# Rescheduling of the batch-boundary iteration: normalisation and splitting of the next batch's x tiles, the q/k projections, and the rope, rounding and weight-split steps that follow them

A Trainium2 kernel in raw Bass, reviewed for correctness before it was run.

## The reference

~~~python
import numpy as np
import jax
import jax.numpy as jnp
def _softmax(x, axis=-1):
    return jax.nn.softmax(x, axis=axis)
def _gelu(x):
    return jax.nn.gelu(x, approximate=True)
def _silu(x):
    return jax.nn.silu(x)
def _sigmoid(x):
    return jax.nn.sigmoid(x)
def _layernorm(x, axis=-1, eps=1e-5):
    m = jnp.mean(x, axis=axis, keepdims=True)
    v = jnp.var(x, axis=axis, keepdims=True)
    return (x - m) / jnp.sqrt(v + eps)
def _scatter_add(tgt, idx, src, axis=0):
    return tgt.at[idx].add(src)
def _segment_sum(src, seg, n):
    return jax.ops.segment_sum(src, seg, n)
kernel_name = 'mk_conv_preact_d1_conv_nhwc768_04c878'
def setup_inputs(seed: int = 0):
    np.random.seed(seed)
    _w = jnp.asarray
    def _rec_inputs():
        import jax
        import jax.numpy as jnp
        _gk = jax.random.key(seed)
        x = -0.0001538 + 1 * jax.random.normal(jax.random.fold_in(_gk, 1), (8, 32, 32, 768), jnp.float32)
        return x
    x = _rec_inputs()
    def _L0_conv_setup():
        import jax, jax.numpy as jnp
        import numpy as np
        NUM_HEADS = 12
        DIM = 768
        HEAD_DIM = DIM // NUM_HEADS
        SCALE = HEAD_DIM ** (-0.5)
        def _rot_half(t):
            d = t.shape[-1] // 2
            return jnp.concatenate([-t[..., d:], t[..., :d]], axis=-1)
        def _apply_rope_cat(t, rope):
            sin, cos = jnp.split(rope, 2, axis=-1)
            return t * cos + _rot_half(t) * sin
        key = jax.random.key(seed)
        ks = jax.random.split(key, 6)
        B, H, W = (8, 32, 32)
        x = jax.random.normal(ks[0], (B, H, W, DIM), dtype=jnp.float32)
        rope = jax.random.normal(ks[1], (H * W, 2 * HEAD_DIM), dtype=jnp.float32)
        qkv_w = jax.random.normal(ks[2], (DIM, 3 * DIM), dtype=jnp.float32) * DIM ** (-0.5)
        qkv_b = jax.random.normal(ks[3], (3 * DIM,), dtype=jnp.float32) * 0.02
        proj_w = jax.random.normal(ks[4], (DIM, DIM), dtype=jnp.float32) * DIM ** (-0.5)
        proj_b = jax.random.normal(ks[5], (DIM,), dtype=jnp.float32) * 0.02
        return {'x': x, 'rope': rope, 'qkv_w': qkv_w, 'qkv_b': qkv_b, 'proj_w': proj_w, 'proj_b': proj_b}
    _L0_conv_all = _L0_conv_setup()
    _L0_conv_in = {k: v for k, v in _L0_conv_all.items() if k in ('rope', 'qkv_w', 'qkv_b', 'proj_w', 'proj_b', )}
    del _L0_conv_all
    return {
        "x": x,
        "L0_conv_rope": _L0_conv_in["rope"],
        "L0_conv_qkv_w": _L0_conv_in["qkv_w"],
        "L0_conv_qkv_b": _L0_conv_in["qkv_b"],
        "L0_conv_proj_w": _L0_conv_in["proj_w"],
        "L0_conv_proj_b": _L0_conv_in["proj_b"],
    }
def reference(x, L0_conv_rope, L0_conv_qkv_w, L0_conv_qkv_b, L0_conv_proj_w, L0_conv_proj_b):
    import jax
    import jax.numpy as jnp
    def _L0_conv_ref(x, rope, qkv_w, qkv_b, proj_w, proj_b):
        import jax, jax.numpy as jnp
        import numpy as np
        NUM_HEADS = 12
        DIM = 768
        HEAD_DIM = DIM // NUM_HEADS
        SCALE = HEAD_DIM ** (-0.5)
        def _rot_half(t):
            d = t.shape[-1] // 2
            return jnp.concatenate([-t[..., d:], t[..., :d]], axis=-1)
        def _apply_rope_cat(t, rope):
            sin, cos = jnp.split(rope, 2, axis=-1)
            return t * cos + _rot_half(t) * sin
        B, H, W, C = x.shape
        N = H * W
        nh, hd = (NUM_HEADS, HEAD_DIM)
        qkv = jnp.einsum('bnc,cd->bnd', x.reshape(B, N, C), qkv_w) + qkv_b
        qkv = qkv.reshape(B, N, 3, nh, hd).transpose(2, 0, 3, 1, 4)
        q, k, v = (qkv[0], qkv[1], qkv[2])
        q = _apply_rope_cat(q, rope)
        k = _apply_rope_cat(k, rope)
        attn = jnp.einsum('bhqd,bhkd->bhqk', q * SCALE, k)
        attn = jax.nn.softmax(attn, axis=-1)
        out = jnp.einsum('bhqk,bhkd->bhqd', attn, v)
        out = out.transpose(0, 2, 1, 3).reshape(B, H, W, C)
        return jnp.einsum('bhwc,cd->bhwd', out, proj_w) + proj_b
    def _gn(v, G=32, eps=1e-5):
        B_, H_, W_, C_ = v.shape
        g = v.reshape(B_, H_, W_, G, C_ // G)
        m = jnp.mean(g, axis=(1, 2, 4), keepdims=True)
        s = jnp.var(g, axis=(1, 2, 4), keepdims=True)
        return ((g - m) / jnp.sqrt(s + eps)).reshape(v.shape)
    def _ln_c(v, eps=1e-6):
        m = jnp.mean(v, axis=-1, keepdims=True)
        s = jnp.var(v, axis=-1, keepdims=True)
        return (v - m) / jnp.sqrt(s + eps)
    def _ln_t(v, eps=1e-5):
        m = jnp.mean(v, axis=-1, keepdims=True)
        s = jnp.var(v, axis=-1, keepdims=True)
        return (v - m) / jnp.sqrt(s + eps)
    def _to_tokens(v):
        B_, H_, W_, C_ = v.shape
        return v.reshape(B_, H_ * W_, C_)
    def _from_tokens(t, like):
        return t.reshape(like.shape)
    x = x + _L0_conv_ref(_gn(x), L0_conv_rope, L0_conv_qkv_w, L0_conv_qkv_b, L0_conv_proj_w, L0_conv_proj_b)
    return x
_drawn_inputs = setup_inputs
def setup_inputs(seed=0):
    import zlib
    import numpy as np
    out = dict(_drawn_inputs(seed))
    spreads = {}
    factors = {'L0_conv_proj_b': 2.98}
    for name, (base, spread) in spreads.items():
        noise = np.random.default_rng([zlib.crc32(name.encode()), seed]).standard_normal(out[name].shape)
        drawn = base * np.exp(spread * noise) if base else spread * noise
        out[name] = jnp.asarray(drawn.astype(out[name].dtype))
    for name, factor in factors.items():
        out[name] = (out[name] * factor).astype(out[name].dtype)
    return out
~~~

## The kernel before

This version passed the check below.

Parts that the change does not touch are left out, as marked.

~~~python
from contextlib import ExitStack
import concourse.bass as bass
from concourse import mybir
B, N, C, H = 8, 1024, 768, 12
D = C // H
P = 128
CT = C // P
PAIRS = H // 2
GROUP = C // 32
GROUP_P = GROUP // CT
Q = 512
KT = N // P
STEPS = 2 * 2 * (KT // 2)
UNITS = 4
EPS = 1e-5
SCALE = float(D) ** -0.5
WSLOTS = PAIRS + 2
PROD = 3 * CT
MID, PRE, LAST, FINAL = "mid", "pre", "last", "final"
X_JOBS = [("tr", 1), ("q", 0), ("q", 1), ("k", 0), ("k", 1), ("v", 0), ("v", 1), ("tr", 0)]
X_FIRST = 7
V_PLAN = {8: ([("v", 0, 2)], [("v", 0, 3)]), 9: ([("v", 0, 4)], [("v", 0, 4)]), 10: ([("v", 0, 5)], []),
          11: ([("v", 1, 4)], [("v", 1, 3)]), 12: ([("v", 1, 3)], [("v", 1, 3)]),
          13: ([("v", 1, 3)], [("v", 1, 2)])}
MID_PLAN = {0: ([], [("q", 0, 8)]), 1: ([("q", 0, 5)], [("q", 0, 5)]),
            2: ([("q", 1, 5)], [("q", 1, 5)]), 3: ([("q", 1, 4)], [("q", 1, 4)]),
            4: ([("k", 0, 5)], [("k", 0, 5)]), 5: ([("k", 0, 4)], [("k", 0, 4)]),
            6: ([("k", 1, 6)], [("k", 1, 6)]), 7: ([("k", 1, 6)], []),
            **V_PLAN}
LAST_PLAN = {**MID_PLAN, 0: ([], [("q", 0, 6)]), 1: ([("q", 0, 3)], [("q", 0, 3)]),
             2: ([("q", 0, 3)], [("q", 0, 3)]), 3: ([("q", 1, 9)], [("q", 1, 9)])}
X_PLAN = {MID: MID_PLAN, PRE: MID_PLAN, LAST: LAST_PLAN, FINAL: {}}
EVAC_MID = {1: ("q", 0), 3: ("q", 1), 5: ("k", 0), 7: ("k", 1), 10: ("v", 0), 13: ("v", 1)}
EVAC_LAST = {2: ("q", 0), **{s: job for s, job in EVAC_MID.items() if s > 1}}
EVAC = {MID: EVAC_MID, PRE: EVAC_MID, LAST: EVAC_LAST, FINAL: {}}
NORM = {MID: {}, PRE: {14: (0, 1)}, LAST: {0: (2, 3), 1: (4,), 2: (5,)}, FINAL: {}}
SPLIT = {**NORM, PRE: {15: (0, 1)}}
def mx(head, half, i, nxt=False):
    return [("max", head, half, i, nxt)]
Y_PLAN = {
    0: ([], mx(0, 1, 2), mx(0, 1, 3), []),
    1: (mx(0, 1, 4), mx(0, 1, 5), mx(0, 1, 6), []),
    2: (mx(0, 1, 7), [("row", 0, 1, False)], [], [("sum", -1)]),
    3: (mx(1, 0, 0), mx(1, 0, 1), mx(1, 0, 2), []),
    4: (mx(1, 0, 3), mx(1, 0, 4), mx(1, 0, 5), []),
    5: (mx(1, 0, 6), mx(1, 0, 7), [("row", 1, 0, False)], []),
    6: ([("sum", 0)], [], mx(1, 1, 0), mx(1, 1, 1)),
    7: (mx(1, 1, 2), mx(1, 1, 3), [], []),
    8: (mx(1, 1, 4), mx(1, 1, 5), mx(1, 1, 6), []),
    9: (mx(1, 1, 7), [("row", 1, 1, False)], [], []),
    10: ([], [("sum", 1)], [], []),
    11: ([], [], mx(0, 0, 0, True), []),
    12: (mx(0, 0, 1, True), mx(0, 0, 2, True), mx(0, 0, 3, True), [("sum", 2)]),
    13: (mx(0, 0, 4, True), mx(0, 0, 5, True), mx(0, 0, 6, True), []),
    14: (mx(0, 0, 7, True), [("row", 0, 0, True)], [], []),
    15: (mx(0, 1, 0, True), [], mx(0, 1, 1, True), []),
}
Y_FIRST = 11
def y_plan(kind):
    keep = lambda jobs: [j for j in jobs if kind != FINAL or j[-1] is not True]
    return [tuple(keep(jobs) for jobs in Y_PLAN.get(s, ([], [], [], []))) for s in range(STEPS)]
def y_index(kind):
    order = [j for places in y_plan(kind) for jobs in places for j in jobs]
    return {j: n for n, j in enumerate(order)}
Y_JOBS = len(y_index(MID))
Y_LAST = len(y_index(FINAL))
ROW_0 = y_index(MID)[("row", 0, 0, True)]
POOL_SETUP, DVE_SETUP = 6, 8
def ahead(eng, *values):
    for value in values:
        if not isinstance(value, int):
            eng.to_reg(value)
    return values
def each_iteration(eng, body):
    with eng.Fori(0, B - 1) as b:
        with eng.Fori(0, PAIRS - 2) as p:
            body(b * PAIRS + p, b, p, MID)
        body(b * PAIRS + (PAIRS - 2), b, PAIRS - 2, PRE)
        body(b * PAIRS + (PAIRS - 1), b, PAIRS - 1, LAST)
    with eng.Fori(0, PAIRS - 1) as p:
        body(p + (B - 1) * PAIRS, B - 1, p, MID)
    body(B * PAIRS - 1, B - 1, PAIRS - 1, FINAL)
def phase1(nc, xT, wqkv, bqkv, ropeT, od, rd):
    fp32, f32r = mybir.dt.float32, mybir.dt.float32r
    ALU, ACT, AX = mybir.AluOpType, mybir.ActivationFunctionType, mybir.AxisListType
    x_v = xT.rearrange("b (p t) n -> b t p n", t=CT)
    w_v = wqkv.rearrange("s o (p t) n -> s o p (t n)", t=CT)
    with ExitStack() as ctx:
        def sb(name, shape, dt=fp32):
            return ctx.enter_context(nc.sbuf_tensor(name, shape, dt))
        def ps(name, shape):
            return ctx.enter_context(nc.psum_tensor(name, shape, fp32))
        def sem(name):
            return ctx.enter_context(nc.semaphore(name))
# ... lines 95 to 167 left out
        def x_tile(b, t):
            if isinstance(b, int) and b == 0:
                return [raw["q"][:], raw["k"][:], raw["v"][:], rot[:], recip_b[:], xs[:, 0, :]][t]
            return xs[:, t % 2, :]
        def x_count(it, job):
            return it * len(X_JOBS) + X_FIRST + X_JOBS.index(job) + 1
        def y_count(it, n):
            return it * Y_JOBS + Y_FIRST + n + 1
        def w_job(it, o):
            return it * 3 + {"k": 4, "v": 5, "q": 6}[o]
        def x_taken(it, job):
            return x_count(it, job) + 1
        def y_taken(it, n):
            return y_count(it, n) + 1
        W_BUF = {"q": 0, "k": 1, "v": 0}
        block = ctx.enter_context(nc.Block())
        @block.sync
        def _(sp):
            def load_w(job, slot, o):
                job, slot = ahead(sp, job, slot)
                if not (isinstance(job, int) and job == 0):
                    sp.wait_ge(wlo_done, job)
                sp.dma_start(w_raw[:], w_v[bass.ds(slot, 1), "qkv".index(o)]).then_inc(w_load, 16)
            def load_norm_tile(b, t, stats_done=None):
                b, split = ahead(sp, b, b * CT + (t - 1))
                if stats_done is not None:
                    sp.wait_ge(xst_done, *ahead(sp, stats_done))
                if t >= 2:
                    sp.wait_ge(xlo_done, split)
                sp.dma_start(xs[:, t % 2, :], x_v[bass.ds(b, 1), t]).then_inc(xn_load[t % 2], 16)
            def rotate(e, o):
                taken, used = ahead(sp, x_taken(e - 1, (o, 1)), e * 2 + "qk".index(o))
                sp.wait_ge(x_free, taken)
                if not (isinstance(used, int) and used == 0):
                    sp.wait_ge(add_done, used)
                for to, src in ((0, 32), (32, 0), (64, 96), (96, 64)):
# ... lines 204 to 212 left out
            def sums_to_columns(it, h, taken):
                lo_rows, taken = ahead(sp, it * 4 + (3 if h == 0 else 1), taken)
                sp.wait_ge(lorow_done, lo_rows)
                sp.wait_ge(y_free, taken)
                sp.dma_start(cols[:, 0, :], rows[0:1, :]).then_inc(cols_load, 16)
                sp.dma_start(cols[:, 1, :], rows[D:D + 1, :]).then_inc(cols_load, 16)
            def spread_reciprocals(it, h):
                recips, stored, outputs = ahead(sp, it * 2 + (2 if h == 0 else 1),
                                                it * 32 + (32 if h == 0 else 16), it * 32 + 16)
                sp.wait_ge(recip_done, recips)
                sp.dma_start(rd.rearrange("(p j) -> p j", j=KT), cols_inv[:]).then_inc(rd_store, 16)
                sp.wait_ge(rd_store, stored)
                if h == 0:
                    sp.wait_ge(od_store, outputs)
                sp.dma_start(recip_b[h * D:h * D + D, :],
                             rd.rearrange("(o n) -> o n", o=1).to_broadcast([D, N])).then_inc(rb_load, 16)
            def store_output(it, h):
                slot, outputs = ahead(sp, it + 1 if h == 0 else it, it * 2 + (3 if h == 0 else 2))
                sp.wait_ge(out_done, outputs)
                sp.dma_start(od[bass.ds(slot, 1), h * D:h * D + D, :],
                             recip_b[h * D:h * D + D, :]).then_inc(od_store, 16)
            def load_first(t):
                sp.dma_start(x_tile(0, t), x_v[0, t]).then_inc(x0_load[t], 16)
            for t in range(CT // 2):
                load_first(t)
            for h in range(2):
                sp.dma_start(sin2[h * D:h * D + D, :], ropeT[0:D, :]).then_inc(consts_dma, 16)
                sp.dma_start(cos2[h * D:h * D + D, :], ropeT[D:2 * D, :]).then_inc(consts_dma, 16)
            sp.dma_start(bias[:].rearrange("p a o -> p (a o)"), bqkv).then_inc(consts_dma, 16)
            load_w(0, 0, "q")
            for t in range(CT // 2, CT):
                load_first(t)
            load_w(1, 0, "k")
            load_w(2, 0, "v")
            rotate(0, "q")
            rotate(0, "k")
            spread(2, 0, "q", "k")
            load_w(3, 1, "q")
            def body(it, b, p, kind):
                e = it + 1
                nxt = kind != FINAL
                Y = y_index(kind)
                slot = (p + 1) % PAIRS if kind == LAST else p + 1
                old, split = ahead(sp, it * STEPS + 1, it * 2 + 2)
                sp.wait_ge(st_done, old)
                spread(split, 1, "q", "k")
                if kind == LAST:
                    load_norm_tile(b + 1, 4)
                elif nxt and not (isinstance(b, int) and b == B - 1):
                    used, normed, nb = ahead(sp, it + CT, b * CT + CT, b + 1)
                    sp.wait_ge(xst_done, used)
                    sp.wait_ge(xlo_done, normed)
                    sp.dma_start(xs[:, 0, :], x_v[bass.ds(nb, 1), bass.ds(p, 1)]).then_inc(xst_load, 16)
                if nxt:
                    load_w(w_job(it, "k"), slot, "k")
                if kind == LAST:
                    load_norm_tile(b + 1, 5)
                if kind == PRE:
                    used, nb = ahead(sp, it + (CT + 1), b + 1)
                    sp.wait_ge(xst_done, used)
                    sp.dma_start(xs[:, 0, :], x_v[bass.ds(nb, 1), CT - 1]).then_inc(xst_load, 16)
                sums_to_columns(it, 1, y_taken(it, Y[("sum", -1)]))
                if nxt:
                    load_w(w_job(it, "v"), slot, "v")
                    rotate(e, "q")
                spread_reciprocals(it, 1)
                if nxt:
                    load_w(w_job(it, "q"), p + 2, "q")
                    rotate(e, "k")
                store_output(it, 1)
                if nxt:
                    old, split = ahead(sp, it * STEPS + (STEPS // 2 + 1), e * 2 + 1)
                    sp.wait_ge(st_done, old)
                    spread(split, 0, "q")
                    spread(*ahead(sp, e * 2 + 2), 0, "k")
                if kind == PRE:
                    load_norm_tile(b + 1, 1, it + (CT + 2))
                    load_norm_tile(b + 1, 0)
                sums_to_columns(it, 0, y_taken(it, Y[("sum", 1)]))
                spread_reciprocals(it, 0)
                if kind == PRE:
                    load_norm_tile(b + 1, 2)
                    load_norm_tile(b + 1, 3)
                store_output(it, 0)
            each_iteration(sp, body)
            it = B * PAIRS
            sums_to_columns(it, 1, y_taken(it - 1, Y_LAST))
            spread_reciprocals(it, 1)
            store_output(it, 1)
            sp.wait_ge(od_store, it * 32 + 16)
        @block.gpsimd
        def _(pool):
            g = nc.gpsimd
            g.memset(ident[:], 0.0).then_inc(pool_setup, 1)
# ... lines 307 to 319 left out
            g.affine_select(out=gv, in_=gv, compare_op=ALU.is_ge, fill=0.0, base=GROUP_P - 1,
                            pattern=[[GROUP_P, P // GROUP_P], [0, GROUP_P]],
                            channel_multiplier=-1).then_inc(pool_setup, 1)
            def split_w(job, o, free):
                pool.wait_ge(whi_done, job + 1)
                if free is not None:
                    pool.wait_ge(x_done, free)
                g.tensor_tensor(w_lo[:, W_BUF[o], :], w_raw[:], w_hi[:, W_BUF[o], :],
# ... lines 328 to 332 left out
            def add_up(it, s, Y):
# ... lines 334 to 337 left out
                if r == 1:
                    pool.wait_ge(fold_done, it * 4 + u + 1)
                    g.tensor_tensor(acc[:], p_hi[:, 0], p_hi[:, 1], ALU.add).then_inc(acc_done, 1)
                else:
                    pool.wait_ge(acc_done, it * 12 + 3 * u + r + 2)
                    g.tensor_tensor(acc[:], acc[:], p_hi[:, r], ALU.add).then_inc(acc_done, 1)
                if r == 3:
                    pool.wait_ge(acc_done, it * 12 + 3 * u + 6)
                    pool.wait_ge(y_done, y_count(it, Y[("sum", u - 1)]))
                    g.tensor_tensor(acc_sum[:], acc[:, 0], acc[:, 1], ALU.add).then_inc(fold_done, 1)
            def normalise(it, h, folds=None):
                if h == 1:
                    pool.wait_ge(fold_done, folds)
                pool.wait_ge(rb_load, it * 32 + (32 if h == 0 else 16))
                pool.wait_ge(u_free, it * 4 + (3 if h == 0 else 1))
                part = slice(h * D, h * D + D)
                g.tensor_tensor(recip_b[part, :], numer[part, :], recip_b[part, :],
                                ALU.mult).then_inc(out_done, 1)
                if h == 1:
                    pool.wait_ge(out_done, it * 2 + 2)
            def group_rstd(b):
                pool.wait_ge(gn_dve, b * 5 + 5)
                g.tensor_tensor(rstd[:], gvar[:], minus_half[:], ALU.pow).then_inc(gn_pool, 1)
            split_w(0, "q", None)
            group_rstd(0)
            split_w(1, "k", None)
            split_w(2, "v", 2)
            rope(0, "q")
            rope(0, "k")
            split_w(3, "q", 6)
            def body(it, b, p, kind):
                Y = y_index(kind)
                nxt = kind != FINAL
                for s in range(STEPS):
                    if nxt and s == 8:
                        rope(it + 1, "k")
                    if s + 1 < STEPS:
                        add_up(it, s + 1, Y)
                    if nxt and s == 2:
                        split_w(w_job(it, "k"), "k", it * 8 + 4)
                    if kind == PRE and s == 12:
                        group_rstd(b + 1)
                    if nxt and s == 5:
                        rope(it + 1, "q")
                    if s == 6:
                        normalise(it, 1, it * 4 + 3)
                    if nxt and s == 4:
                        split_w(w_job(it, "v"), "v", x_count(it, ("q", 1)))
                    if s == 14:
                        normalise(it, 0)
                    if nxt and s == 14:
                        split_w(w_job(it, "q"), "q", x_count(it, ("v", 1)))
            each_iteration(pool, body)
            normalise(B * PAIRS, 1, B * PAIRS * 4 + 1)
        @block.scalar
        def _(act):
            a = nc.scalar
            def split_w(job, o, free):
                act.wait_ge(w_load, job * 16 + 16)
                if free is not None:
                    act.wait_ge(x_done, free)
                a.copy(w_hi[:, W_BUF[o], :], w_raw[:]).then_inc(whi_done, 1)
            def exps(it, s):
                u, r = divmod(s, 4)
                act.wait_ge(st_done, it * STEPS + s + 2)
                act.wait_ge(pv_done, it * STEPS + s + 1)
                act.wait_ge(acc_done, it * 12 + 3 * u + max(r, 1))
                a.activation(p_hi[:, r], st[:, s % 2], ACT.Exp, scale=SCALE).then_inc(hi_done, 1)
                a.activation(st[:, s % 2], st[:, s % 2], ACT.Exp, scale=SCALE).then_inc(exp_done, 1)
            def evacuate(e, count, o, half):
                act.wait_ge(bias_done, e + 1)
                if o != "v" and half == 0 and not (isinstance(e, int) and e == 0):
                    act.wait_ge(qklo_done, e * 2 + ("qk".index(o) - 1))
                act.wait_ge(x_done, count)
                n = "qkv".index(o)
                a.activation(raw[o][:, half * Q:half * Q + Q], bx[:], ACT.Identity,
                             bias=bias_now[:, n:n + 1]).then_inc(x_free, 1)
            def round_qk(e, o):
                n = "qk".index(o)
                act.wait_ge(add_done, e * 2 + n + 1)
                if not (isinstance(e, int) and e == 0):
                    act.wait_ge(set_load[1], e * 96)
                a.copy(hi[o][:], raw[o][:]).then_inc(qkhi_done, 1)
            def v_hi(e, h, count, free):
                act.wait_ge(x_done, count)
                if free is not None:
                    act.wait_ge(pv_done, free)
                a.copy(vs[h][:, :, D:2 * D], bx[:].rearrange("p (t d) -> p t d", d=D)).then_inc(vhi_done, 1)
# ... lines 426 to 428 left out
            def hi_sum_row(it, u, count):
                act.wait_ge(y_done, count)
                if u == 0:
                    act.wait_ge(cols_load, it * 64 + 32)
                elif u == 2:
                    act.wait_ge(cols_load, it * 64 + 64)
                half = u % 2
                a.copy(rows[0:1, half * Q:half * Q + Q], by[0:1, :]).then_inc(y_free, 1)
            def unit_out(it, u):
# ... lines 438 to 440 left out
                if u == 0:
                    act.wait_ge(cols_load, it * 64 + 32)
                elif u == 2:
                    act.wait_ge(cols_load, it * 64 + 64)
                half = u % 2
# ... lines 446 to 448 left out
                a.copy(xn_hi[:, t, :], x_tile(b, t)).then_inc(xhi_done, 1)
            def round_tiles(b, s, kind):
                for t in SPLIT[kind].get(s, ()):
                    round_x(b + 1, t)
            split_w(0, "q", None)
            for t in range(CT):
                round_x(0, t)
            split_w(1, "k", None)
            act.wait_ge(consts_dma, 80)
            act.wait_ge(dve_setup, DVE_SETUP)
            act.wait_ge(pool_setup, POOL_SETUP)
            evacuate(0, 1, "q", 0)
            evacuate(0, 2, "q", 1)
            split_w(2, "v", 2)
            evacuate(0, 3, "k", 0)
            evacuate(0, 4, "k", 1)
            round_qk(0, "q")
            evacuate(0, 5, "v", 0)
            evacuate(0, 6, "v", 1)
            round_qk(0, "k")
            v_hi(0, 0, 7, None)
            split_w(3, "q", 6)
            minus_max_row(0, 0, 0, Y_FIRST - 2)
            exps(0, 0)
            def body(it, b, p, kind):
                Y, plan = y_index(kind), y_plan(kind)
                nxt = kind != FINAL
                e = it + 1
                for s in range(STEPS):
                    if s == 0:
                        v_hi(it, 1, x_count(it, ("tr", 1)), it * STEPS + 4)
                    if s < STEPS - 1 or nxt:
                        exps(it, s + 1)
                    ended = EVAC[kind].get(s)
                    early = ended and ended not in [job[:2] for job in X_PLAN[kind][s][1]]
                    if early:
                        evacuate(e, x_count(it, ended), *ended)
                    if nxt and s == 7:
                        round_qk(e, "q")
                    if nxt and s == 9:
                        round_qk(e, "k")
                    if kind == LAST:
                        round_tiles(b, s, kind)
                    for j in [j for place in plan[s] for j in place]:
                        if j[0] == "row":
                            minus_max_row(e if j[-1] else it, j[1], j[2], y_count(it, Y[j]))
                        elif j[0] == "sum":
                            hi_sum_row(it, j[1], y_count(it, Y[j]))
                    if kind == PRE:
                        round_tiles(b, s, kind)
                    if s % 4 == 3:
                        unit_out(it, s // 4)
                    if ended and not early:
                        evacuate(e, x_count(it, ended), *ended)
                    if nxt and s == 2:
                        split_w(w_job(it, "k"), "k", it * 8 + 4)
                    if nxt and s == 4:
                        split_w(w_job(it, "v"), "v", x_count(it, ("q", 1)))
                    if nxt and s == 13:
                        split_w(w_job(it, "q"), "q", x_count(it, ("v", 1)))
                    if nxt and s == 14:
                        v_hi(e, 0, x_count(it, ("tr", 0)), it * STEPS + 12)
            each_iteration(act, body)
            hi_sum_row(B * PAIRS, -1, y_count(B * PAIRS - 1, Y_LAST))
        @block.vector
        def _(dve):
            v = nc.vector
            def bn_halves(tile, k):
                v.bn_stats(stats[:, bass.ds(k * 2, 1), :], tile[:, 0:Q])
                v.bn_stats(stats[:, bass.ds(k * 2 + 1, 1), :], tile[:, Q:N]).then_inc(xst_done, 1)
            def tile_stats(n, k):
                dve.wait_ge(xst_load, n * 16 + 16)
                bn_halves(xs[:, 0, :], k)
            def partition_stats(b, n):
                dve.wait_ge(xst_done, n)
                v.memset(gdev[:], 0.0)
                v.bn_aggr(mv[:], stats[:].rearrange("p k s -> p (k s)")).then_inc(gn_dve, 1)
            def group_mean(b):
                dve.wait_ge(gn_pe, b * 2 + 1)
                v.tensor_copy(gmean[:], by[:, 0:1]).then_inc(gn_dve, 1)
                dve.wait_ge(gn_dve, b * 5 + 2)
                v.tensor_tensor(gdev[:, 0:1], mv[:, 0:1], gmean[:], ALU.subtract).then_inc(gn_dve, 1)
                dve.wait_ge(gn_dve, b * 5 + 3)
                v.scalar_tensor_tensor(gdev[:, 1:2], gdev[:, 0:1], gdev[:, 0:1], mv[:, 1:2],
                                       ALU.mult, ALU.add).then_inc(gn_dve, 1)
            def group_variance(b):
                dve.wait_ge(gn_pe, b * 2 + 2)
                v.tensor_scalar(gvar[:], by[:, 2:3], EPS, None, ALU.add).then_inc(gn_dve, 1)
            def norm_tile(b, t):
                if t == 0:
                    dve.wait_ge(gn_pool, b + 1)
                if not (isinstance(b, int) and b == 0):
                    dve.wait_ge(xn_load[t % 2], b * 48 + (16 * (t // 2) - 32))
                v.tensor_scalar(x_tile(b, t), x_tile(b, t), gmean[:], rstd[:],
# ... lines 543 to 574 left out
            def unit_sum(it, u):
# ... lines 576 to 579 left out
                if u == 0:
                    dve.wait_ge(out_done, it * 2 + 1)
                elif u == 2:
                    dve.wait_ge(out_done, it * 2 + 2)
                v.tensor_tensor(numer[h * D:h * D + D, half * Q:half * Q + Q], u2[0:D, :], t1[:],
                                ALU.add).then_inc(u_free, 1)
            def reciprocals(it, h):
                n = it * 2 + (2 if h == 0 else 1)
                dve.wait_ge(cols_load, it * 64 + (64 if h == 0 else 32))
                v.tensor_tensor(cols[:, 0, :], cols[:, 0, :], cols[:, 1, :], ALU.add).then_inc(colsum_done, 1)
                dve.wait_ge(colsum_done, n)
# ... lines 591 to 633 left out
            def body(it, b, p, kind):
                Y, plan = y_index(kind), y_plan(kind)
                nxt = kind != FINAL
                e = it + 1
                def maxima(jobs):
# ... lines 639 to 641 left out
                for s in range(STEPS):
                    if kind == PRE and s == 11:
                        group_mean(b + 1)
                    if kind == PRE and s == 12:
                        group_variance(b + 1)
                    maxima(plan[s][0])
                    if s == 0:
                        v_lo(it, 1)
                    if nxt and s == 9:
                        rope_add(e, "k")
                    maxima(plan[s][1])
                    if s < STEPS - 1 or nxt:
                        p_low(it, s + 1)
                    maxima(plan[s][2] + plan[s][3])
                    if nxt and s == 8:
                        qk_lo(e, "q")
                    if nxt and s == 9:
                        qk_lo(e, "k")
                    if nxt and s == 0:
                        pair_bias(0 if kind == LAST else p + 1)
                    for t in NORM[kind].get(s, ()):
                        norm_tile(b + 1, t)
                    for t in SPLIT[kind].get(s, ()):
                        x_lo(b + 1, t)
                    if s == 4:
                        reciprocals(it, 1)
                    if kind == MID and s == 10 and not (isinstance(b, int) and b == B - 1):
                        tile_stats(it, p)
                    if kind == PRE and s == 2:
                        tile_stats(it, CT - 2)
                    if kind == PRE and s == 10:
                        tile_stats(it + 1, CT - 1)
                        partition_stats(b + 1, it + (CT + 2))
                    if s == 13:
                        reciprocals(it, 0)
                    if s % 4 == 3:
                        unit_sum(it, s // 4)
                    if nxt and s == 6:
                        rope_add(e, "q")
                    if nxt and s == 14:
                        v_lo(e, 0)
            each_iteration(dve, body)
            reciprocals(B * PAIRS, 1)
        @block.tensor
        def _(pe):
            t_ = nc.tensor
            def project(e, o, half, first, last, xc, w):
                for i in range(first, last):
                    t, kind = divmod(i, 3)
                    if i == 0:
                        pe.wait_ge(x_free, xc)
                        pe.wait_ge(wlo_done, w + 1)
                    wt, xt = ((w_hi, xn_hi), (w_hi, xn_lo), (w_lo, xn_hi))[kind]
                    m = t_.matmul(bx[:], wt[:, W_BUF[o], t * P:t * P + P], xt[:, t, half * Q:half * Q + Q],
                                  start=i == 0, stop=i == PROD - 1)
                    if i == PROD - 1:
                        m.then_inc(x_done, 1)
            def transpose_v(h, xc):
                pe.wait_ge(x_free, xc)
                part = slice(h * D, h * D + D)
                t_.matmul(bx[:, 0:D], raw["v"][part, 0:P], ident[part, part], start=True, stop=True)
                for t in range(1, KT):
                    m = t_.transpose(bx[:, t * D:t * D + D], raw["v"][part, t * P:t * P + P], ident[part, part])
                m.then_inc(x_done, 1)
            def group_average(b, part, yc=None):
                if yc is not None:
                    pe.wait_ge(y_free, yc)
                pe.wait_ge(gn_dve, b * 5 + (4 if part else 1))
                src, col = (gdev[:, 1:2], 2) if part else (mv[:, 0:1], 0)
                t_.matmul(by[:, col:col + 1], group[:], src, start=True, stop=True).then_inc(gn_pe, 1)
            def scores(it, s):
                h, half, kp = s // 8 % 2, s // 4 % 2, s % 4
                if s % 4 == 0:
                    pe.wait_ge(set_load[h], (it + s // STEPS) * 96 + 96)
                    if s % STEPS == 0:
                        pe.wait_ge(y_free, y_taken(it + s // STEPS - 1, ROW_0))
                    else:
                        pe.wait_ge(y_free, y_taken(it, y_index(MID)[("row", h, half, False)]))
                pe.wait_ge(lo_done, it * STEPS + s + 1)
                for j in range(2):
# ... lines 722 to 727 left out
            def values(it, s):
                u, kp = divmod(s, 4)
                h = u // 2
                if kp == 0:
                    if u == 0:
                        pe.wait_ge(x_free, x_taken(it - 1, ("tr", 0)))
                    elif u == 2:
                        pe.wait_ge(x_free, x_taken(it, ("tr", 1)))
                    pe.wait_ge(u_free, it * 4 + u + 1)
# ... lines 737 to 746 left out
            def y_job(it, e, j, count):
                pe.wait_ge(y_free, count)
                if j[0] == "max":
# ... lines 750 to 753 left out
                    m = t_.matmul(by[:], qa[h][:, qt * P:qt * P + P], ka[h][:, kh * Q:kh * Q + Q],
                                  start=True, stop=True)
                elif j[0] == "row":
                    _, h, half, _ = j
                    pe.wait_ge(negm_done, e * 4 + 2 * h + half + 1)
                    for i in range(4):
                        m = t_.matmul(by[:, i * P:i * P + P], neg_m[:, i:i + 1].to_broadcast([P, P]),
                                      ident_r[:], start=True, stop=True)
                else:
                    pe.wait_ge(fold_done, it * 4 + j[1] + 2)
                    m = t_.matmul(by[:], ones[:], acc_sum[:], start=True, stop=True)
# ... lines 765 to 781 left out
            def body(it, b, p, kind):
# ... lines 783 to 785 left out
                def projections(s, part):
                    for o, half, n in X_PLAN[kind].get(s, ([], []))[part]:
# ... lines 788 to 790 left out
                        while i < done[(o, half)]:
                            m = n
                            if kind == LAST and (o, half) == ("q", 0):
                                pe.wait_ge(xlo_done, b * CT + (CT + i // 3 + 1))
                                m = 3
                            project(e, o, half, i, i + m, x_count(it, (o, half)), w)
                            i += m
                def y_jobs(jobs):
                    for j in jobs:
                        y_job(it, e if j[-1] is True else it, j, y_count(it, Y[j]))
                for s in range(STEPS):
                    if s == 0:
                        transpose_v(1, x_count(it, ("tr", 1)))
                    if s < STEPS - 1 or kind != FINAL:
                        scores(it, s + 1)
                    if kind == PRE and s == 12:
                        pe.wait_ge(gn_dve, (b + 1) * 5 + 5)
                    y_jobs(plan[s][0])
                    projections(s, 0)
                    if kind != FINAL and s == 14:
                        transpose_v(0, x_count(it, ("tr", 0)))
                    y_jobs(plan[s][1])
                    values(it, s)
                    if kind == PRE and s == 11:
                        pe.wait_ge(gn_dve, (b + 1) * 5 + 2)
                    y_jobs(plan[s][2])
                    projections(s, 1)
                    y_jobs(plan[s][3])
                    if kind == PRE and s == 10:
                        group_average(b + 1, 0, y_taken(it, Y[("sum", 1)]))
                    if kind == PRE and s == 11:
                        group_average(b + 1, 1, y_taken(it, Y[("max", 0, 0, 0, True)]))
            each_iteration(pe, body)
            last = B * PAIRS - 1
            y_job(last, last, ("sum", 3), y_count(last, Y_LAST))
def phase2(nc, xT, wp, bp, od, out):
    fp32, f32r = mybir.dt.float32, mybir.dt.float32r
    ALU = mybir.AluOpType
# ... lines 829 to 832 left out
    with ExitStack() as ctx:
        def sb(name, shape, dt=fp32):
            return ctx.enter_context(nc.sbuf_tensor(name, shape, dt))
        def sem(name):
            return ctx.enter_context(nc.semaphore(name))
# ... lines 838 to 844 left out
        banks = [ctx.enter_context(nc.psum_tensor(f"proj{c}", [P, Q], fp32)) for c in range(CT)]
# ... lines 846 to 857 left out
        def _(sp):
# ... lines 859 to 862 left out
            def load(b, h, first):
                cols = slice(h * Q, h * Q + Q)
                b, slot, split, stored = ahead(sp, b, b * PAIRS + 1, b * 2 + (h - 2), b * 16)
                if not first:
                    sp.wait_ge(lo_done, split)
                if not (first and h == 0):
                    sp.dma_start(att[h][:], od_v[:, bass.ds(slot, PAIRS), cols]).then_inc(att_load[h], 16)
                if not first:
                    sp.wait_ge(out_store[h], stored)
                sp.dma_start(res[h][:], x_v[bass.ds(b, 1), :, :, cols]).then_inc(res_load[h], 16)
# ... lines 873 to 887 left out
        def _(act):
# ... lines 889 to 893 left out
            def split(b, h, first):
                act.wait_ge(att_load[h], b * 16 if h == 0 else b * 16 + 16)
                if not first:
                    act.wait_ge(proj_done, b * 12 + (6 * h - 6))
                nc.scalar.copy(att_hi[h][:], att[h][:]).then_inc(hi_done, 1)
# ... lines 899 to 903 left out
        def _(dve):
# ... lines 905 to 912 left out
            def split(b, h, first):
                dve.wait_ge(hi_done, b * 2 + h)
                if not first:
                    dve.wait_ge(proj_done, b * 12 + (6 * h - 6))
                nc.vector.tensor_tensor(att_lo[h][:], att[h][:], att_hi[h][:], ALU.subtract).then_inc(lo_done, 1)
# ... lines 918 to 958 left out
def build(nc, xT, wqkv, bqkv, ropeT, wp, bp, out):
    fp32 = mybir.dt.float32
    od = nc.dram_tensor("attention_out", [B * PAIRS + 1, P, N], fp32, kind="Internal").ap()
    rd = nc.dram_tensor("reciprocals", [N], fp32, kind="Internal").ap()
    phase1(nc, xT, wqkv, bqkv, ropeT, od, rd)
    phase2(nc, xT, wp, bp, od, out)
def kernel(x, L0_conv_rope, L0_conv_qkv_w, L0_conv_qkv_b, L0_conv_proj_w, L0_conv_proj_b):
# ... lines 966 to 979 left out
    args = [nc.dram_tensor(n, v.shape, mybir.dt.from_np(v.dtype), kind="ExternalInput").ap()
            for n, v in arrays.items()]
    out = nc.dram_tensor("yT", [B, C, N], mybir.dt.float32, kind="ExternalOutput").ap()
    build(nc, *args, out)
# ... lines 984 to 987 left out
~~~

## The change

In the iteration that crosses to the next batch (`LAST`), the q projection consumes x tiles that are still being loaded, normalised and split into high and low parts. The change gives that chain more room. Normalise and split now fall in different steps, two tiles at a time, and the q projection is spread to step 4, with q1, k0 and k1 packed into steps 4 to 7. The evacuations of q0, q1 and k0, the v weight split, rope on q, its add and its rounding each move one or more steps later to match. The load of tile 4 is queued after the k weights so that those weights start first.

~~~diff
--- before.py
+++ after.py
@@ -26,16 +26,17 @@
             2: ([("q", 1, 5)], [("q", 1, 5)]), 3: ([("q", 1, 4)], [("q", 1, 4)]),
             4: ([("k", 0, 5)], [("k", 0, 5)]), 5: ([("k", 0, 4)], [("k", 0, 4)]),
             6: ([("k", 1, 6)], [("k", 1, 6)]), 7: ([("k", 1, 6)], []),
             **V_PLAN}
-LAST_PLAN = {**MID_PLAN, 0: ([], [("q", 0, 6)]), 1: ([("q", 0, 3)], [("q", 0, 3)]),
-             2: ([("q", 0, 3)], [("q", 0, 3)]), 3: ([("q", 1, 9)], [("q", 1, 9)])}
+LAST_PLAN = {0: ([], [("q", 0, 6)]), 2: ([("q", 0, 3)], [("q", 0, 3)]), 4: ([("q", 0, 6)], [("q", 1, 9)]),
+             5: ([("q", 1, 9)], [("k", 0, 9)]), 6: ([("k", 0, 9)], [("k", 1, 9)]), 7: ([("k", 1, 9)], []),
+             **V_PLAN}
 X_PLAN = {MID: MID_PLAN, PRE: MID_PLAN, LAST: LAST_PLAN, FINAL: {}}
 EVAC_MID = {1: ("q", 0), 3: ("q", 1), 5: ("k", 0), 7: ("k", 1), 10: ("v", 0), 13: ("v", 1)}
-EVAC_LAST = {2: ("q", 0), **{s: job for s, job in EVAC_MID.items() if s > 1}}
+EVAC_LAST = {4: ("q", 0), 5: ("q", 1), 6: ("k", 0), **{s: job for s, job in EVAC_MID.items() if s > 6}}
 EVAC = {MID: EVAC_MID, PRE: EVAC_MID, LAST: EVAC_LAST, FINAL: {}}
-NORM = {MID: {}, PRE: {14: (0, 1)}, LAST: {0: (2, 3), 1: (4,), 2: (5,)}, FINAL: {}}
-SPLIT = {**NORM, PRE: {15: (0, 1)}}
+NORM = {MID: {}, PRE: {14: (0, 1)}, LAST: {0: (2, 3), 2: (4, 5)}, FINAL: {}}
+SPLIT = {MID: {}, PRE: {15: (0, 1)}, LAST: {1: (2, 3), 3: (4, 5)}, FINAL: {}}
 def mx(head, half, i, nxt=False):
     return [("max", head, half, i, nxt)]
 Y_PLAN = {
     0: ([], mx(0, 1, 2), mx(0, 1, 3), []),
@@ -255,18 +256,17 @@
                 slot = (p + 1) % PAIRS if kind == LAST else p + 1
                 old, split = ahead(sp, it * STEPS + 1, it * 2 + 2)
                 sp.wait_ge(st_done, old)
                 spread(split, 1, "q", "k")
-                if kind == LAST:
-                    load_norm_tile(b + 1, 4)
-                elif nxt and not (isinstance(b, int) and b == B - 1):
+                if kind in (MID, PRE) and not (isinstance(b, int) and b == B - 1):
                     used, normed, nb = ahead(sp, it + CT, b * CT + CT, b + 1)
                     sp.wait_ge(xst_done, used)
                     sp.wait_ge(xlo_done, normed)
                     sp.dma_start(xs[:, 0, :], x_v[bass.ds(nb, 1), bass.ds(p, 1)]).then_inc(xst_load, 16)
                 if nxt:
                     load_w(w_job(it, "k"), slot, "k")
                 if kind == LAST:
+                    load_norm_tile(b + 1, 4)
                     load_norm_tile(b + 1, 5)
                 if kind == PRE:
                     used, nb = ahead(sp, it + (CT + 1), b + 1)
                     sp.wait_ge(xst_done, used)
@@ -376,13 +376,13 @@
                     if nxt and s == 2:
                         split_w(w_job(it, "k"), "k", it * 8 + 4)
                     if kind == PRE and s == 12:
                         group_rstd(b + 1)
-                    if nxt and s == 5:
+                    if nxt and s == (6 if kind == LAST else 5):
                         rope(it + 1, "q")
                     if s == 6:
                         normalise(it, 1, it * 4 + 3)
-                    if nxt and s == 4:
+                    if nxt and s == (5 if kind == LAST else 4):
                         split_w(w_job(it, "v"), "v", x_count(it, ("q", 1)))
                     if s == 14:
                         normalise(it, 0)
                     if nxt and s == 14:
@@ -482,9 +482,9 @@
                     ended = EVAC[kind].get(s)
                     early = ended and ended not in [job[:2] for job in X_PLAN[kind][s][1]]
                     if early:
                         evacuate(e, x_count(it, ended), *ended)
-                    if nxt and s == 7:
+                    if nxt and s == (8 if kind == LAST else 7):
                         round_qk(e, "q")
                     if nxt and s == 9:
                         round_qk(e, "k")
                     if kind == LAST:
@@ -501,9 +501,9 @@
                     if ended and not early:
                         evacuate(e, x_count(it, ended), *ended)
                     if nxt and s == 2:
                         split_w(w_job(it, "k"), "k", it * 8 + 4)
-                    if nxt and s == 4:
+                    if nxt and s == (5 if kind == LAST else 4):
                         split_w(w_job(it, "v"), "v", x_count(it, ("q", 1)))
                     if nxt and s == 13:
                         split_w(w_job(it, "q"), "q", x_count(it, ("v", 1)))
                     if nxt and s == 14:
@@ -675,9 +675,9 @@
                     if s == 13:
                         reciprocals(it, 0)
                     if s % 4 == 3:
                         unit_sum(it, s // 4)
-                    if nxt and s == 6:
+                    if nxt and s == (7 if kind == LAST else 6):
                         rope_add(e, "q")
                     if nxt and s == 14:
                         v_lo(e, 0)
             each_iteration(dve, body)
~~~

## The check

The check is the build for the chip, then a run in the instruction-level simulator with its race detector on. The run must end, and the outputs must be finite and agree with the reference within bounds. The ways it can end:

A. it passes
B. a data race: two accesses to the same memory (SBUF, PSUM or DRAM) that nothing orders, a PSUM bank conflict among them
C. a semaphore race: a wait that different increments can meet, or an increment or clear that is not ordered with a wait and can change what the wait sees
D. deadlock or hang: instructions wait on each other for ever, whether the build finds the cycle, the simulator stops, or the run times out
E. NaN or inf turns up in an output or on the way
F. wrong values: finite, but they differ from the reference by more than the check allows
G. a read of memory that was never written or still holds another tile's data, or an access out of bounds
H. the build refuses the kernel: no space, an operand or instruction that the hardware rules do not allow, or a check of the builder such as low-precision accumulation
I. the chip stops the program with an error

## The review, before the run

Only `LAST` changes. The new condition `kind in (MID, PRE)` selects the same iterations for the statistics load as the old `elif`.

**Projection counts.**
- q0 is 6+3+3+6 = 18. q1, k0 and k1 are 9+9 each. v is unchanged. All equal `PROD` = 18, and the order still follows `X_JOBS`, so `x_count` and `x_taken` hold.
- `EVAC_LAST` is 4:q0, 5:q1, 6:k0, 7:k1, 10:v0, 13:v1. Each of the first four jobs ends in part 0 of its step, and part 1 names another job or nothing. So `early` is true and ACT evacuates before any later wait.
- PE's part-1 job then finds `x_free` raised. The single `bx` bank stays strictly alternating.

**x tiles.**
- DVE normalises 2,3 at s=0, splits them at s=1, normalises 4,5 at s=2 and splits them at s=3. ACT rounds at s=1 and s=3, right after `exps`, using the same `SPLIT` table.
- The load of tile 4 into `xs[:, 0]` waits for `xlo_done` ≥ (b+1)*6+3, which is tile 2's split. Tile 5 waits for +4. The split follows ACT's rounding, so both readers of the slot are finished.
- For b+1=1, t=4, `norm_tile` waits for 48+32-32 = 48, three loads of that parity. That is exact.
- PE waits per tile: `pe.wait_ge(xlo_done, b * CT + (CT + i // 3 + 1))`. Tiles 2 and 3 are read at s=2, tiles 4 and 5 at s=4, each one step after its split. q1 and k run later in PE order.

**SP order.**
- `load_w` for k waits for `wlo_done` ≥ it*3+4, the previous iteration's q split, so it cannot hold up tile 4 in a cycle.
- `sums_to_columns(it, 1)` follows the two tile loads and so now needs DVE s=1. Its first consumers are `unit_out` at ACT s=3 and `reciprocals` at DVE s=4. No cycle.

**v weights.** `W_BUF` shares slot 0 between q and v. Both splits wait for `x_count(it, ("q", 1))` = it*8+10, reached at PE s=5 part 0. ACT's split at s=5 comes after evacuating q1, and Pool's is at s=5 too. PE needs v at s=8. SP's q load waits for this split and comes after `rotate(e, "q")`, so that also closes.

**Rope chain.**
- q1 leaves at ACT s=5. SP rotates, Pool ropes at s=6 after `add_up(it, 7)`, and DVE adds at the end of s=7 after `unit_sum`. ACT rounds at s=8 and DVE takes the low part at s=8 after `p_low(it, 9)`.
- Rounding left at ACT s=7 would have closed a loop: `unit_out` sits behind the rounding, `unit_sum` waits for it, and the add follows `unit_sum`. The rounding moved with the add.
- For k, `rotate(e, "k")` needs the q add (DVE s=7) and k1's evacuation (ACT s=7). Pool ropes k at s=8 and DVE adds at s=9, as before.
- ACT's `exps(it, 11)` needs only Pool's `add_up(it, 7)`, issued before rope q. `exps(it, 12)` needs `add_up(it, 9)`, after rope k, which does not depend on it.

**Y bank.** At s=6, sum 0 precedes the k0 matmuls. ACT evacuates k0 and then copies the row. PE's next max waits for that copy before part 1 starts k1. No cycle.

**Least trusted place.** Pool s=6 now runs `add_up(7)`, rope q, `normalise(it, 1)`. The `fold_done` wait inside `normalise` used to cover the Pool instruction directly before it, and now rope stands between. The visible rope hand-offs concern `raw` and `rot`. `normalise` uses `numer` and `recip_b`, guarded by `u_free`, `rb_load` and `out_done`. No shared bytes are visible, and the chain from `rotate` to `spread_reciprocals` does not need `normalise`. The rope body is not shown, which leaves a little doubt.

**Other.** Numerics and accumulation order per output are unchanged. There are no new buffers or operands. `X_PLAN[LAST]` lacks keys 1 and 3, but PE uses `.get`, and ACT indexes it only where `EVAC_LAST` has an entry.

Chances: A 0.87, B 0.04, C 0.01, D 0.05, E 0.005, F 0.01, G 0.005, H 0.005, I 0.005.

Forecast: A

## The result

The version failed with a data race.

~~~text
RaceCondition: Serialization hazard (Pool instruction with Q7 core 4 reading SBUF partitions 64-79 then Pool instruction with Q7 core 0 reading SBUF partitions 64-79): the earlier instruction is Pool instruction #161 and engine Pool is only synchronized with Pool instructions through #159 when the current instruction issues; two Q7 cores both reading, or both writing, the same 16 SBUF partitions at the same time can corrupt data and hang the Pool engine (seen on trn2 hardware). Make the Pool engine wait for the earlier instruction's completion before it issues the current one.
Earlier instruction:
I-1245 :  PL TensorTensor out=[dt.float32@rot_set:[[1024, 128], [1, 1024]]] in=[dt.float32@rot_set:[[1024, 128], [1, 1024]], dt.float32@sin2_set:[[1024, 128], [1, 1024]]] op=AluOpType.mult  update:S[mul_done]++1
Current instruction:
I-1255 :  PL TensorTensor wait:S[u_free]>=R[Pool_tmp_1162] out=[dt.float32@recip_b_set+65536:[[1024, 64], [1, 1024]]] in=[dt.float32@numer_set+65536:[[1024, 64], [1, 1024]], dt.float32@recip_b_set+65536:[[1024, 64], [1, 1024]]] op=AluOpType.mult  update:S[out_done]++1
~~~

## The repair

A later version passed the same check. Against the failing version:

~~~diff
--- before.py
+++ after.py
@@ -371,22 +371,22 @@
                 for s in range(STEPS):
                     if nxt and s == 8:
                         rope(it + 1, "k")
                     if s + 1 < STEPS:
                         add_up(it, s + 1, Y)
                     if nxt and s == 2:
                         split_w(w_job(it, "k"), "k", it * 8 + 4)
                     if kind == PRE and s == 12:
                         group_rstd(b + 1)
+                    if s == 6:
+                        normalise(it, 1, it * 4 + 3)
                     if nxt and s == (6 if kind == LAST else 5):
                         rope(it + 1, "q")
-                    if s == 6:
-                        normalise(it, 1, it * 4 + 3)
                     if nxt and s == (5 if kind == LAST else 4):
                         split_w(w_job(it, "v"), "v", x_count(it, ("q", 1)))
                     if s == 14:
                         normalise(it, 0)
                     if nxt and s == 14:
                         split_w(w_job(it, "q"), "q", x_count(it, ("v", 1)))
             each_iteration(pool, body)
             normalise(B * PAIRS, 1, B * PAIRS * 4 + 1)
         @block.scalar
~~~

## Why

The fault is the place given to `rope(it + 1, "q")` in Pool's program for `LAST`. The change moved it from step 5 to step 6 with `if nxt and s == (6 if kind == LAST else 5):`. That line stands after `add_up(it, s + 1, Y)` and before `if s == 6:` / `normalise(it, 1, it * 4 + 3)`.

`normalise` with h = 1 works on `part = slice(h * D, h * D + D)`, which is partitions 64 to 127. The current instruction shows this: its offset is 65536 = 64 * 1024, with 64 partitions. The earlier instruction is a rope multiply on `rot` and `sin2` over all 128 partitions. By the message, core 4 reads partitions 64-79 in the full-width instruction, and core 0 reads them in the one that starts at 64. If nothing makes Pool wait between the two, core 0 can start the second while core 4 is still in the first.

The old code had that wait. `normalise` begins, for h = 1 only, with `pool.wait_ge(fold_done, folds)`, where folds is it*4+3. `add_up(it, 7, Y)` has u = 1 and r = 3 and ends in the add that raises `fold_done`. The wait at r == 1, `it * 4 + u + 1`, shows that it*4+2 stands before unit 1's fold, so it*4+3 is exactly that fold. With rope at step 5, the fold was the last Pool instruction before `normalise`, and waiting for it covered rope too.

In `LAST` the order became `add_up(it, 7)`, rope q, `normalise(it, 1)`. The same wait was still met by the fold, but rope's multiplies now came after the fold. The message says Pool is synchronized only through #159 and the hazard is with #161. This fits #159 being the fold and #160 and #161 being rope's multiplies, but the body of `rope` is left out, so the numbers 159 and 160 are not proved.

The other waits do not help. #161 raises `mul_done`, which no printed line of `normalise` waits for. `rb_load` comes from `spread_reciprocals(it, 1)` and `u_free` from DVE's `unit_sum`, and neither visibly waits for rope q of the next pair.

Only the `LAST` body has this order. In `MID` and `PRE` rope q runs before `add_up(it, 7)`, and rope k at step 8 follows `normalise`.

The repair moves the two lines of `normalise` above rope. The fold is again the instruction directly before it. After `normalise`, `pool.wait_ge(out_done, it * 2 + 2)` makes Pool wait for that instruction before rope starts, so the other side of the change of cores is ordered as well. This cures the hazard, because the two instructions are now ordered by completion. For `MID` and `PRE` the move changes nothing, since rope is not at step 6 there. The printed code shows no cycle either: `normalise` needs `rotate(e, "q")` only through SP's order and does not need rope itself. The repaired version passed.

The failing version's new `LAST_PLAN`, `EVAC_LAST`, `NORM`, `SPLIT`, load order, v weight split, rounding step and add step are kept unchanged by the repair, as is rope's move to step 6, so none of them had to be undone to cure this failure. A wait on `mul_done` before `normalise` should also order the pair (not run).

The message does not name the `LAST` trip in which the checker stopped.

## On a chip

By the tool message, two Q7 cores reading the same 16 partitions at once can corrupt data and hang the Pool engine, as seen on trn2 hardware, so harm is possible whenever the two overlap. The Trainium skill's GPSIMD Engine Reference supports the missing order: consecutive Pool instructions are not a barrier between the Q7 cores. It describes stale reads after another core's write; the read-against-read harm rests on the tool message alone, and no chip run is shown.

## The review in hindsight

The review found the place and half of the mechanism: "The `fold_done` wait inside `normalise` used to cover the Pool instruction directly before it, and now rope stands between." It then set most of the doubt aside with "No shared bytes are visible", kept "a little doubt" for the rope body that is not shown, and gave B 0.04.

That step assumed that two Pool instructions can conflict only over the same tensor bytes, and that program order covers the rest. It never asked why `normalise` waits on Pool's own semaphores at all.

The printed code gives the hint. For h = 1 there is a wait for `fold_done` before and for `out_done` after, and both are raised by Pool itself. For h = 0 there is neither, although the operands are the same tensors. The only difference in the operands is the partition half: 0 to 63, or 64 to 127. A pair of waits that guards only the upper half points to the start partition and the cores rather than to the bytes.

The page's fixed map of core to partitions does not by itself say that core 0 takes partition 64 when an instruction starts there. That core 0 did so here is plain only from the tool message. The lost cover was visible all the same, and the asymmetric guards should have kept B well above 0.04.

The remaining checks, of counts, evacuations and SP order, agree with the repaired version, which keeps all those changes and passes.

## What to carry to other kernels

When a change moves a GpSimd instruction, check the wait or explicit drain before each neighbour that starts at a different partition: it must cover the last Pool instruction that has another start partition than the neighbour and, like it, reads, or like it, writes, any of the same 16 partitions, not merely an earlier one. Pool instructions with different start partitions can put two Q7 cores on the same 16 partitions even when they share no tensor, so disjoint bytes do not close the question. An engine's wait on its own semaphore, present for one partition half and absent for the other, should prompt a check that no instruction of that engine now stands between the one it waits for and the one it guards.
